# A change to a kernel

A Trainium2 kernel in raw Bass. Each change is traced through the code before it is run; then its result is given, and at the end why.

## The inputs

From the reference program:

~~~python
kernel_name = 'mk_macaron_d2_jaxref_r8_0cad33'
~~~

The reference program's inputs, by name, type and shape:

~~~text
L0_attn_x: float32 [4, 256, 512]
L0_attn_wq: float32 [512, 512]
L0_attn_wk: float32 [512, 128]
L0_attn_wv: float32 [512, 128]
L0_attn_wo: float32 [512, 512]
L0_ffn_gate_w: float32 [8, 512]
L0_ffn_base_w: float32 [512, 512]
L0_ffn_base_b: float32 [512]
L0_ffn_lora_A: float32 [8, 16, 512]
L0_ffn_lora_B: float32 [8, 512, 16]
L1_attn_in_proj_w: float32 [18560, 512]
L1_attn_conv_w: float32 [10240, 1, 4]
L1_attn_conv_b: float32 [10240]
L1_attn_dt_bias: float32 [128]
L1_attn_D: float32 [128]
L1_attn_norm_w: float32 [8192]
L1_attn_out_proj_w: float32 [512, 8192]
L1_ffn_W_gate: float32 [1376, 512]
L1_ffn_W_up: float32 [1376, 512]
L1_ffn_W_down: float32 [512, 1376]
~~~

## The kernel

This version passes the check below. Parts that the changes do not touch are left out, as marked.

~~~python
from contextlib import ExitStack
import numpy as np
import concourse.bass as bass
from concourse import mybir
ALU = mybir.AluOpType
ACT = mybir.ActivationFunctionType
F32 = mybir.dt.float32
F32R = mybir.dt.float32r
BF16 = mybir.dt.bfloat16
AX = mybir.AxisListType
P = 128
B, S, D = 4, 256, 512
KC = D // P
NT = B * S // P
EPS = 1e-5
# ... lines 16 to 18 left out
NH, NKV, HD = 32, 8, 16
NQKV = (NH + 2 * NKV) * HD
F = 1376
NF = -(-F // P)
MH, MP, NG, NST = 128, 64, 8, 128
INTER = MH * MP
TPG = INTER // NG // P
GROUP = INTER // NG
SLOTA, SLOTB = 6, 4
C_ID, C_MASK, C_NEG, C_A, C_IOTA, C_COS, C_SIN = 0, 128, 512, 640, 768, 776, 808
C_POW = 840
C_LOW = 848
C_END = 976
# ... lines 32 to 35 left out
def build(nc, x_in, w0_in, b0_in, lb_in, wqkv_in, wo_in, fa_in, fb_in, ma_in, mb_in, dtw_in, chp_in, cst_in, out):
    ctx = ExitStack()
    top = [-(-nc.sbuf_base // 64) * 64]
    def place(name, shape, dt, at=None):
        size = int(np.prod(shape[1:])) * (2 if dt == BF16 else 4)
        where = top[0] if at is None else at
        t = nc.alloc_sbuf_tensor_at(name, shape, dt, offset=where)
        if at is None:
            top[0] += -(-size // 32) * 32
        assert where + size <= nc.sbuf_usable_end, name
        return t
    x = place("x", [P, NT, D], F32)
    xTh = place("xTh", [P, KC, NT * P], F32R)
    xTl = place("xTl", [P, KC, NT * P], F32R)
    cst = place("cst", [P, C_END], F32)
    chp = place("chp", [P, CP_END], F32)
    work = place("work", [P, 2, D], F32)
# ... lines 53 to 58 stand in the diff
    slotB_at = top[0]
    wBh = place("wBh", [P, SLOTB, 512], F32R)
    wBl = place("wBl", [P, SLOTB, 512], F32R)
    rawA = place("rawA", [P, SLOTA, 512], F32, slotA_at + SLOTA * 512 * 4)
    rawB = place("rawB", [P, SLOTB, 512], F32, slotB_at + SLOTB * 512 * 4)
# ... lines 64 to 123 left out
    oacc = place("oacc", [P, NT, D], F32)
# ... lines 125 to 139 left out
    yTh = place("yTh", [P, 2, NT * P], F32R)
    yTl = place("yTl", [P, 2, NT * P], F32R)
    sq = place("sq", [P, NT * P], F32)
    sqt = place("sqt", [P, 512], F32)
    ss = place("ss", [P, NT], F32)
    rstd = place("rstd", [P, NT], F32)
# ... lines 146 to 148 left out
    ps = ctx.enter_context(nc.psum_tensor("ps", [P, 8, 512], F32))
# ... lines 150 to 152 left out
    ones = cst[:, C_MASK + P:C_MASK + P + 1]
    low = cst[:, C_LOW:C_LOW + P]
    def sem(name):
        return ctx.enter_context(nc.semaphore(name))
# ... lines 157 to 165 left out
    x_new = sem("x_tile_updated")
    ln_var, ln_rstd, ln_norm, ln_tp, ln_hi, ln_lo = (
        sem(n) for n in ("ln_variance", "ln_rstd", "ln_normalized", "ln_transposed", "ln_hi", "ln_lo"))
# ... lines 169 to 173 left out
        sem(n) for n in ("a_projected", "a_v_ready", "a_rope_ready", "a_qk_transposed", "a_qT_ready", "a_kT_ready"))
    a_qh, a_ql, a_kh, a_kl, a_pt2 = (
        sem(n) for n in ("a_q_hi", "a_q_lo", "a_k_hi", "a_k_lo", "a_probsT_second_ready"))
    a_s, a_nm, a_exp, a_rc, a_p, a_tr, a_pt, a_pv, a_ohi, a_olo, a_o = (
        sem(n) for n in ("a_scores", "a_negmax", "a_exp", "a_recip", "a_probs", "a_probs_transposed", "a_probsT_ready",
                         "a_pv", "a_out_hi", "a_out_lo", "a_out_projected"))
    rawA_s = [sem(f"rawA_loaded{i}") for i in range(SLOTA)]
    rawB_s = [sem(f"rawB_loaded{i}") for i in range(SLOTB)]
    A_hi, A_lo, B_hi, B_lo = (sem(n) for n in ("wA_hi", "wA_lo", "wB_hi", "wB_lo"))
    f_gu, f_g, f_h, f_hh, f_hl = (
        sem(n) for n in ("f_gate_up", "f_silu", "f_hidden", "f_hidden_hi", "f_hidden_lo"))
    m_dtp, m_dts, m_dtd, m_dtt, m_dA, m_cst, m_csf, m_end, m_u, m_wdt, m_erow, m_ctt, m_ctok, m_scr = (
        sem(n) for n in ("m_dt_product", "m_dt_act", "m_dt_ready", "m_dt_transposed", "m_dA", "m_cumsum", "m_cs_ready",
                         "m_to_chunk_end", "m_chunk_end_decay", "m_end_weights", "m_start_decay", "m_cs_transposed",
                         "m_cs_tokens", "m_scratch_written"))
    m_dttok = sem("m_dt_tokens")
    m_in, m_acc, m_tap, m_conv, m_gate = (
        sem(n) for n in ("m_in_product", "m_conv_start", "m_conv_taps", "m_conv_silu", "m_gate_silu"))
    m_cb, m_cbm, m_exp, m_s, m_tr, m_xdt = (
        sem(n) for n in ("m_cb_product", "m_cb_masked", "m_exp", "m_s", "m_x_transposed", "m_xdt"))
    m_rows = [sem(f"m_rows_loaded{i}") for i in range(2)]
    m_y, m_yx, m_yg, m_yhi, m_ylo, m_sq, m_ss, m_out, m_osum = (
        sem(n) for n in ("m_y", "m_y_skip", "m_y_gated", "m_y_hi", "m_y_lo", "m_sq", "m_sumsq", "m_out_product",
                         "m_out_summed"))
    m_sqt = sem("m_square")
# ... lines 199 to 204 stand in the diff
    A0M = 2 * 2 * NF
    A0G = A0M + 1
    NA_G = 2 + 2 * TPG
    A0F = A0G + NG * NA_G
    B0G = 2 * NF
    B0F = B0G + NG * TPG
    GCH = 2 * NA_G
    XCH = 4 + 2 * TPG
    OB = 2 * NF
    DN = [0, OB + NT * NG * TPG // 2]
    FREE = 2
# ... lines 216 to 221 stand in the diff
        return (k, t) if t < NT else (k + 1, t - NT)
    def ln_steps(i, k):
        steps = {1 + j: (k, AHEAD + j) for j in range(NT - AHEAD)}
        if i == 0:
            steps.update({NF + 2 + j: (k + 1, j) for j in range(AHEAD)})
        return steps
    block = ctx.enter_context(nc.Block())
    def next_step(v, g):
        return (v + 1, g) if v < TPG - 1 else (0, g + 1)
# ... lines 231 to 243 left out
    def _(sp):
# ... lines 245 to 265 left out
        def load_B(n, src, g=0, per=0):
# ... lines 267 to 269 left out
            elif m >= B0G or per:
                sp.wait_ge(m_out, g * (NT * per // 2) + OB + NT * ((m - B0G) // 2 + 1))
            elif m >= 0:
                sp.wait_ge(m_out, m + 1)
# ... lines 274 to 285 left out
        def mamba_B(i, g):
            src = mb_in[g * TPG + i] if isinstance(g, int) else mb_in[bass.ds(g * TPG + i, 1)].squeeze(0)
            load_B(B0G + i, src, g, TPG)
        def mamba_rows(v, g):
            k = g * TPG + v
            if not (isinstance(k, int) and k < 2):
                sp.wait_ge(m_y, 2 * (k - 1) + FREE)
            h = slice(2 * k, 2 * k + 2) if isinstance(k, int) else bass.ds(2 * k, 2)
            sp.dma_start(eb[:, v % 2, :, :, :], scr[h].partition_broadcast(P)).then_inc(m_rows[v % 2], 16)
# ... lines 295 to 302 stand in the diff
        swiglu_loads(0, 0, True)
        load_A(A0M, dtw_in)
        for i in range(6):
            mamba_A(i, 0)
# ... lines 307 to 312 left out
        sp.wait_ge(m_scr, 32)
        mamba_rows(0, 0)
        step(0, 0)
        for g in range(NG - 1):
# ... lines 317 to 323 stand in the diff
        for t in range(NT):
            sp.wait_ge(x_new, XB[5] + NT + t + 1)
            sp.dma_start(ot[:, t, :], x[:, t, :]).then_inc(out_s, 16)
        sp.wait_ge(out_s, 16 * NT)
    @block.gpsimd
    def _(pool):
        nc.gpsimd.memset(vv[:, :, :, :], 0.0).then_inc(pads, 1)
        def layer_rstd(k, t):
            pool.wait_ge(ln_var, 8 * k + t + 1)
            s = t % 2
            nc.gpsimd.tensor_tensor(brs[:, s:s + 1], brs[:, s:s + 1], cst[:, C_POW:C_POW + 1],
                                    ALU.pow).then_inc(ln_rstd, 1)
# ... lines 336 to 343 left out
        nc.gpsimd.tensor_scalar(bh[:, :], bh[:, :], 0.5, None, ALU.mult).then_inc(const_b, 1)
        pool.wait_ge(const_b, 1)
        def bias(i, k):
# ... lines 347 to 388 left out
        for n in range(16 * B):
# ... lines 390 to 398 left out
            nc.gpsimd.tensor_tensor(sl, sl, r, ALU.mult).then_inc(a_p, 1)
            if b + 1 < B and 3 <= s < 7:
                key_lo(b + 1, s - 3)
        def lo_A(n, g=0, per=0):
            pool.wait_ge(A_hi, g * per + n + 1)
            slot = n % SLOTA
            nc.gpsimd.tensor_tensor(wAl[:, slot, :], rawA[:, slot, :], wAh[:, slot, :].bitcast(F32),
                                    ALU.subtract).then_inc(A_lo, 1)
        def lo_B(n, g=0, per=0):
            pool.wait_ge(B_hi, g * per + n + 1)
            slot = n % SLOTB
            nc.gpsimd.tensor_tensor(wBl[:, slot, :], rawB[:, slot, :], wBh[:, slot, :].bitcast(F32),
                                    ALU.subtract).then_inc(B_lo, 1)
        for t in range(3):
            layer_rstd(2, t)
# ... lines 414 to 422 stand in the diff
                if s + 2 < 2 * NF or i == 0:
                    lo_A(a0 + 2 * (s + 2))
                    lo_A(a0 + 2 * (s + 2) + 1)
                if s + 1 < 2 * NF:
                    lo_B(b0 + s + 1)
                if s == NF and i == 0:
                    layer_rstd(k + 1, 0)
                    layer_rstd(k + 1, 1)
# ... lines 431 to 441 left out
        def square(v, g, p):
            pool.wait_ge(m_yg, 2 * (g * TPG + v) + p + 1 + FREE)
            half = slice(512 * p, 512 * p + 512)
            y = gt[:, v % 2, half]
            if v == 0:
                pool.wait_ge(m_ss, g + FREE)
                nc.gpsimd.tensor_tensor(sq[:, half], y, y, ALU.mult).then_inc(m_sq, 1)
            else:
                k = g * 2 * (TPG - 1) + 2 * (v - 1) + p + 1
                pool.wait_ge(m_sq, 2 * (g * TPG + v) + p + FREE)
                nc.gpsimd.tensor_tensor(sqt[:, :], y, y, ALU.mult).then_inc(m_sqt, 1)
                pool.wait_ge(m_sqt, k)
                nc.gpsimd.tensor_tensor(sq[:, half], sq[:, half], sqt[:, :], ALU.add).then_inc(m_sq, 1)
        def rstd_of(g):
            pool.wait_ge(m_var, g + 1 + FREE)
            nc.gpsimd.tensor_tensor(rstd[:, :], ss[:, :], cst[:, C_POW:C_POW + NT],
                                    ALU.pow).then_inc(m_rstd, 1)
# ... lines 459 to 475 stand in the diff
        pool.sem_inc(m_rstd, FREE)
        step(0, 0, first=True)
        step(1, 0)
        for g in range(NG - 1):
            for v in range(2, TPG):
# ... lines 481 to 489 stand in the diff
        def layer_hi(k, t, bank):
            act.wait_ge(ln_tp, 8 * k + t + 1)
            nc.scalar.activation(xTh[:, :, t * P:(t + 1) * P], ps[:, bank, :].rearrange("p (k t) -> p k t", k=KC),
                                 ACT.Copy).then_inc(ln_hi, 1)
# ... lines 494 to 502 left out
        for j in range(4):
            nc.scalar.activation(negb[:, j, :], cst[:, C_NEG:C_NEG + P], ACT.Copy).then_inc(act_step, 1)
        def hi_A(n, g=0, per=0):
            act.wait_ge(rawA_s[n % SLOTA], g * (16 * per // SLOTA) + after_slot_fill(n, SLOTA))
            nc.scalar.activation(wAh[:, n % SLOTA, :], rawA[:, n % SLOTA, :], ACT.Copy).then_inc(A_hi, 1)
        def hi_B(n, g=0, per=0):
            act.wait_ge(rawB_s[n % SLOTB], g * (16 * per // SLOTB) + after_slot_fill(n, SLOTB))
            nc.scalar.activation(wBh[:, n % SLOTB, :], rawB[:, n % SLOTB, :], ACT.Copy).then_inc(B_hi, 1)
        def experts(i, k):
            for t in range(-1, NT + AHEAD - 1):
# ... lines 513 to 520 left out
                if 0 <= t < NT:
                    act.wait_ge(l0_max, 8 * i + t + 1)
                    nc.scalar.activation(e2[:, t % 2, :], v8[:, t % 2, 0:1], ACT.Exp, bias=v8[:, t % 2, 1:2],
                                         scale=-1.0).then_inc(l0_exp, 1)
# ... lines 525 to 567 left out
        for n in range(N + LAG + 2):
# ... lines 569 to 583 left out
            if n < 16 * B:
# ... lines 585 to 592 left out
                for j in range(4):
                    nc.scalar.activation(probs(n)[:, 0:nk, j, :],
                                         ps[:, bank:bank + nk, j * P:(j + 1) * P], ACT.Exp,
                                         bias=nm[:, n % 2, j:j + 1], scale=HD ** -0.5,
                                         accum_out=sm[:, n % RS, j:j + 1]).then_inc(a_exp, 1)
                if b + 1 < B and 3 <= s < 7:
                    key_hi(b + 1, s - 3)
# ... lines 600 to 608 stand in the diff
                    hi_A(a0 + 2 * (s + 2))
                    hi_A(a0 + 2 * (s + 2) + 1)
                if s + 1 < 2 * NF:
                    hi_B(b0 + s + 1)
# ... lines 613 to 619 left out
                if s >= 2:
                    act.wait_ge(m_out, DN[i] + s - 1)
# ... lines 622 to 657 left out
        def conv_start(g, c, slot):
# ... lines 659 to 663 left out
            nc.scalar.activation(work[:, k % 2, :], ps[:, c % 3, :], ACT.Identity, bias=param(slot, c // 2, 4),
                                 scale=param(slot, c // 2, 3)).then_inc(m_acc, 1)
        def conv_silu(g, c):
            k = conv_index(0, c)
            tile, half = c // 2, slice(512 * (c % 2), 512 * (c % 2) + 512)
# ... lines 669 to 687 left out
        def spans(v, g, p):
            k = g * TPG + v
            act.wait_ge(m_rows[v % 2], 16 * (g * (TPG // 2) + v // 2 + 1))
            for h in range(2):
                for t in range(4 * p, 4 * p + 4):
                    start = gc1[:, t, h:h + 1] if v == 0 else gc0[:, t, 2 * v + h:2 * v + h + 1]
                    last = nc.scalar.activation(eb[:, v % 2, h, t, :], eb[:, v % 2, h, t, :], ACT.Relu, bias=start,
                                                scale=-1.0)
            last.then_inc(m_neg, 1)
        def decay_exp(v, g, p):
            act.wait_ge(m_neg, 2 * (g * TPG + v) + p + 1)
            e = eb[:, v % 2, :, 4 * p:4 * p + 4, :].rearrange("p h t q -> p h (t q)")
            nc.scalar.activation(e, e, ACT.Exp, scale=-1.0).then_inc(m_exp, 1)
        def y_hi(g, v, p):
            k = g * TPG + v
            act.wait_ge(m_yg, 2 * k + p + 1 + FREE)
            act.wait_ge(m_out, g * (NT * TPG // 2) + OB + NT * (v // 2) - 4 + 4 * p)
            half = slice(512 * p, 512 * p + 512)
            nc.scalar.activation(yTh[:, v % 2, half], gt[:, v % 2, half], ACT.Copy,
                                 scale=param(0, 2 + 2 * v, 6)).then_inc(m_yhi, 1)
        def step(v, g, last=False, first=False):
            gn, todo = step_chunks(v, g, last)
            conv = [c for c in todo if c < 4 or (c // 2) % 2 == 0]
            gate = [c for c in todo if c not in conv]
            slot = 0
            tiles = step_tiles(v, last)
            if v == 0:
                act.wait_ge(m_yhi, 2 * g * TPG + FREE)
            for i in tiles[:len(tiles) // 2]:
                hi_A(A0G + i, g, NA_G)
            if v == 0:
# ... lines 719 to 736 stand in the diff
            conv_start(gn, conv[1], slot)
            for i in tiles[len(tiles) // 2:]:
                hi_A(A0G + i, g, NA_G)
            if len(conv) > 2:
                conv_silu(gn, conv[0])
                conv_start(gn, conv[2], slot)
                conv_silu(gn, conv[1])
# ... lines 744 to 753 left out
            else:
# ... lines 755 to 757 left out
                y_hi(g, v, 0)
            gate_silu(gn, gate[0])
            if len(conv) == 2:
                y_hi(g, v, 1)
            gate_silu(gn, gate[1])
            decay_exp(*vn, 0)
            decay_exp(*vn, 1)
# ... lines 765 to 770 stand in the diff
        conv_start(0, 1, 1)
        for a in range(2):
            act.wait_ge(m_dtt, a + 1)
            nc.scalar.activation(dtt[:, 4 * a:4 * a + 4, :], ps[:, 6 + a, :].rearrange("p (t h) -> p t h", t=4),
# ... lines 775 to 808 left out
        act.sem_inc(m_yhi, FREE)
        step(0, 0, first=True)
        step(1, 0, first=True)
        for g in range(NG - 1):
            for v in range(2, TPG):
# ... lines 814 to 821 stand in the diff
        count = [0]
        def link(ins):
            count[0] += 1
            ins.then_inc(dve_step, 1)
            dve.wait_ge(dve_step, count[0])
        def layer_stats(k, t):
            s = t % 2
            if k == 0:
                dve.wait_ge(x_in_s[t], 16)
            else:
                dve.wait_ge(x_new, XB[k] + t + 1)
            link(nc.vector.bn_stats(bst[:, s, :], x[:, t, :]))
            link(nc.vector.bn_aggr(bmv[:, s, :], bst[:, s, :]))
            nc.vector.tensor_scalar(brs[:, s:s + 1], bmv[:, s, 1:2], EPS, None, ALU.add).then_inc(ln_var, 1)
        def layer_norm(k, t):
            s = t % 2
            dve.wait_ge(ln_rstd, 8 * k + t + 1)
            if 8 * k + t >= 2:
                dve.wait_ge(ln_tp, 8 * k + t - 1)
            nc.vector.tensor_scalar(work[:, s, :], x[:, t, :], bmv[:, s, 0:1], brs[:, s:s + 1],
                                    ALU.subtract, ALU.mult).then_inc(ln_norm, 1)
        def layer_lo(k, t, bank):
            dve.wait_ge(ln_hi, 8 * k + t + 1)
            cols = slice(t * P, (t + 1) * P)
            nc.vector.tensor_tensor(xTl[:, :, cols], ps[:, bank, :].rearrange("p (k t) -> p k t", k=KC),
                                    xTh[:, :, cols].bitcast(F32), ALU.subtract).then_inc(ln_lo, 1)
        def layer(k, first, end, bank, update=None):
            for t in range(first, end + 2):
                if update and t < NT:
                    update(t)
                if t < NT:
                    layer_stats(k, t)
                if first <= t - 1 < NT:
                    layer_norm(k, t - 1)
                if t - 2 >= first:
                    layer_lo(k, t - 2, bank + t % 2)
# ... lines 858 to 943 left out
        def attention():
# ... lines 945 to 962 left out
            for n in range(N + LAG + 4):
# ... lines 964 to 993 left out
                if n >= LAG + 4 and (n - LAG - 4) % 8 == 7:
                    t = (n - LAG - 4) // 8
                    dve.wait_ge(a_o, t + 1)
                    nc.vector.tensor_tensor(x[:, t, :], ps[:, 0, :], x[:, t, :], ALU.add).then_inc(x_new, 1)
        attention()
# ... lines 999 to 1014 stand in the diff
                    dve.wait_ge(f_hl, n - 1)
                nc.vector.tensor_tensor(hs[:, n % 2, :], ps[:, 2 * (n % 2) + 1, :], gs[:, n % 2, :],
                                        ALU.mult).then_inc(f_h, 1)
                if s in steps:
                    layer_lo(*steps[s], 2 - 2 * (n % 2))
# ... lines 1020 to 1032 left out
                if s % NF == NF - 1:
                    dve.wait_ge(m_out, DN[i] + s + 1)
# ... lines 1035 to 1058 left out
        def taps(g, c, which=(1, 2, 3)):
            n, k = conv_index(g, c), conv_index(0, c)
            acc = work[:, k % 2, :].rearrange("p (b l) -> p b l", b=2)
            src = ps[:, c % 3, :].rearrange("p (b l) -> p b l", b=2)
            for j in which:
                if j == 1:
                    dve.wait_ge(m_acc, n + 1)
                else:
                    dve.wait_ge(m_tap, 3 * n + j - 1)
                nc.vector.scalar_tensor_tensor(out=acc[:, :, j:S], in0=src[:, :, 0:S - j],
                                               scalar=param(g, c // 2, 3 - j), in1=acc[:, :, j:S],
                                               op0=ALU.mult, op1=ALU.add).then_inc(m_tap, 1)
# ... lines 1071 to 1076 left out
        def scale_x(v, g, p):
            k = g * TPG + v
            dve.wait_ge(m_tr, 2 * k + p + 1)
            h = slice(2 * k, 2 * k + 2) if isinstance(g, int) else bass.ds(2 * k, 2)
            src = ps[:, TBANK[p], :].rearrange("p (t h d) -> p t h d", t=4, h=2)
            nc.vector.tensor_tensor(xdt[:, 4 * p:4 * p + 4, :].rearrange("p t (h d) -> p t h d", h=2), src,
                                    dtt[:, 4 * p:4 * p + 4, h].unsqueeze(3).to_broadcast([P, 4, 2, MP]), ALU.mult)
            nc.vector.tensor_tensor(xo[:, 2 * p:2 * p + 2, :].rearrange("p t (h d) -> p t h d", h=2), src[:, 0:4:2],
                                    wdt[:, 2 * p:2 * p + 2, h].unsqueeze(3).to_broadcast([P, 2, 2, MP]),
                                    ALU.mult).then_inc(m_xdt, 1)
        def decay_off(v, g, p):
            k = g * TPG + v
            dve.wait_ge(m_rows[v % 2], 16 * (g * (TPG // 2) + v // 2 + 1))
            if v == 0:
                dve.wait_ge(m_cbm, B * (g + 1))
            e = eb[:, v % 2, :, NT + 2 * p:NT + 2 * p + 2, :].rearrange("p h t q -> p h (t q)")
            w = cbO[:, 2 * p:2 * p + 2, :].rearrange("p t q -> p (t q)")
            nc.vector.tensor_tensor(e, e, w.unsqueeze(1).to_broadcast([P, 2, 2 * P]), ALU.mult)
        def decay(v, g, p):
            dve.wait_ge(m_exp, 2 * (g * TPG + v) + p + 1)
            e = eb[:, v % 2, :, 4 * p:4 * p + 4, :].rearrange("p h t q -> p h (t q)")
            w = cbD[:, 4 * p:4 * p + 4, :].rearrange("p t q -> p (t q)")
            nc.vector.tensor_tensor(e, e, w.unsqueeze(1).to_broadcast([P, 2, 4 * P]), ALU.mult).then_inc(m_s, 1)
        def skip(g, v, p):
            k = 2 * (g * TPG + v) + p
            half = slice(512 * p, 512 * p + 512)
            dve.wait_ge(m_y, k + 1 + FREE)
            nc.vector.scalar_tensor_tensor(out=xc[:, v % 2, half], in0=xc[:, v % 2, half],
                                           scalar=param(g, 2 + 2 * v, 5), in1=ps[:, YBANK[p], :], op0=ALU.mult,
                                           op1=ALU.add).then_inc(m_yx, 1)
        def gate(g, v, p):
            k = 2 * (g * TPG + v) + p
            half = slice(512 * p, 512 * p + 512)
            dve.wait_ge(m_yx, k + 1 + FREE)
            dve.wait_ge(m_gate, k + 1)
            nc.vector.tensor_tensor(gt[:, v % 2, half], xc[:, v % 2, half], gt[:, v % 2, half],
                                    ALU.mult).then_inc(m_yg, 1)
        def y_lo(g, v, p):
            half = slice(512 * p, 512 * p + 512)
            dve.wait_ge(m_yhi, 2 * (g * TPG + v) + p + 1 + FREE)
            nc.vector.scalar_tensor_tensor(out=yTl[:, v % 2, half], in0=gt[:, v % 2, half],
                                           scalar=param(g, 2 + 2 * v, 6), in1=yTh[:, v % 2, half].bitcast(F32),
                                           op0=ALU.mult, op1=ALU.subtract).then_inc(m_ylo, 1)
        def update(g, t):
            if t % 4 == 0:
                dve.wait_ge(m_rstd, g + 1 + FREE)
            dve.wait_ge(m_osum, 32 * g + 24 + t + 1 + FREE)
            nc.vector.scalar_tensor_tensor(out=x[:, t, :], in0=oacc[:, t, :], scalar=rstd[:, t:t + 1],
                                           in1=x[:, t, :], op0=ALU.mult, op1=ALU.add).then_inc(x_new, 1)
        def evacuate(v, g, t):
            j = v // 2
            done = 8 * j + t + 1
            dve.wait_ge(m_out, g * (NT * TPG // 2) + OB + done)
            if j == 0:
                if not (isinstance(g, int) and g == 0):
                    update(g - 1, t)
                    dve.wait_ge(x_new, g * NT + XB[4] + t + 1)
                nc.vector.tensor_copy(oacc[:, t, :], ps[:, OBANK[t % 3], :]).then_inc(m_osum, 1)
            else:
                dve.wait_ge(m_osum, 32 * g + done - 8 + FREE)
                nc.vector.tensor_tensor(oacc[:, t, :], ps[:, OBANK[t % 3], :], oacc[:, t, :],
                                        ALU.add).then_inc(m_osum, 1)
        def mean_square(g, bank):
# ... lines 1140 to 1157 stand in the diff
                if v == 0:
                    mean_square(g - 1, 4)
            skip(g, v, 0)
            gate(g, v, 0)
            skip(g, v, 1)
            gate(g, v, 1)
            if len(conv) > 2:
                taps(gn, conv[2])
            y_lo(g, v, 0)
            if len(conv) > 2:
                taps(gn, conv[3])
            y_lo(g, v, 1)
            if len(conv) > 2:
                taps(gn, conv[4])
# ... lines 1172 to 1191 stand in the diff
        nc.vector.tensor_tensor(dA[:, :, :], dtt[:, :, :],
                                cst[:, C_A:C_A + MH].unsqueeze(1).to_broadcast([P, NT, MH]),
                                ALU.mult).then_inc(m_dA, 1)
        dve.wait_ge(m_u, 1)
        nc.vector.tensor_tensor(wdt[:, :, :], wdt[:, :, :], dtt[:, 0:NT:2, :], ALU.mult).then_inc(m_wdt, 1)
        for c in range(2, 6):
            taps(0, c)
        for b in range(B):
            mask_cb(0, b)
        dve.sem_inc(m_yg, FREE)
        dve.sem_inc(m_ylo, FREE)
        dve.sem_inc(m_yx, FREE)
        dve.sem_inc(m_osum, FREE)
# ... lines 1205 to 1209 left out
        decay(0, 0, 0)
        decay(0, 0, 1)
        step(0, 0, first=True)
        step(1, 0)
        step(2, 0)
        for g in range(NG - 1):
            for v in range(3, TPG):
# ... lines 1217 to 1224 stand in the diff
        def mm(o, l, r, start, end, **kw):
            return nc.tensor.matmul(o, l, r, start=start, stop=end, **kw)
        def product(o, lh, ll, rh, rl, start=True, end=True, **kw):
            passes = [(a, b) for l, r in ((lh, rh), (lh, rl), (ll, rh)) for a, b in zip(l, r)]
            for n, (a, b) in enumerate(passes):
                last = mm(o, a, b, start and n == 0, end and n == len(passes) - 1, **kw)
            return last
        def layer_transpose(k, t, bank, single):
            pe.wait_ge(ln_norm, 8 * k + t + 1)
            need = 8 * k + t + (0 if single else -1)
            if need >= 1:
                pe.wait_ge(ln_lo, need)
            for kc in range(KC):
                last = nc.tensor.transpose(ps[:, bank, kc * P:(kc + 1) * P], work[:, t % 2, kc * P:(kc + 1) * P], ident)
            last.then_inc(ln_tp, 1)
        def xT(t):
            cols = slice(t * P, (t + 1) * P)
# ... lines 1242 to 1286 left out
        def attention():
# ... lines 1288 to 1321 left out
            for n in range(N + LAG + 3):
# ... lines 1323 to 1340 left out
                if n >= LAG + 1 and (n - LAG - 1) % 4 == 3 and n - LAG - 1 < N:
# ... lines 1342 to 1349 left out
                    for q, (kc, par) in enumerate(terms):
                        for j in range(4):
                            cols = slice(HD, 3 * HD) if par == 0 else slice(0, 2 * HD)
# ... lines 1353 to 1369 left out
                if n >= LAG + 3 and (n - LAG - 3) % 8 == 7:
                    t = (n - LAG - 3) // 8
                    pe.wait_ge(a_olo, 2 * t + 2)
                    if t >= 1:
                        pe.wait_ge(x_new, XB[2] + t)
# ... lines 1375 to 1379 left out
        def wA(n):
            s = n % SLOTA
            v = [w[:, s, :].rearrange("p (k c) -> p k c", k=KC) for w in (wAh, wAl)]
            return [v[0][:, kc, :] for kc in range(KC)], [v[1][:, kc, :] for kc in range(KC)]
# ... lines 1384 to 1392 stand in the diff
                    half = s // NF
                    if s % NF == 0:
                        pe.wait_ge(ln_lo, 8 * k + 4 + 4 * half)
# ... lines 1396 to 1400 left out
                    for u in range(2):
# ... lines 1402 to 1404 left out
                        cols = slice(512 * half, 512 * half + 512)
# ... lines 1406 to 1411 left out
                if s >= 1:
                    m = s - 1
                    nb = b0 + m
# ... lines 1415 to 1419 left out
                    for q in range(4):
                        cols = slice(q * P, (q + 1) * P)
# ... lines 1422 to 1426 left out
        def in_chunk(g, c):
            tile, half = c // 2, c % 2
# ... lines 1429 to 1442 left out
            cols = slice(512 * half, 512 * half + 512)
            return product(ps[:, c % 3, :], wh, wl, [xTh[:, kc, cols] for kc in range(KC)],
                           [xTl[:, kc, cols] for kc in range(KC)])
        def chunk(g, c):
            in_chunk(g, c).then_inc(m_in, 1)
# ... lines 1448 to 1458 left out
        def transposes(v, g, p):
            k = g * TPG + v
            pe.wait_ge(m_conv, g * XCH + 4 + 2 * v + p + 1)
            if not (isinstance(k, int) and k == 0):
                pe.wait_ge(m_yx, 2 * k + p - 1 + FREE)
            for t in range(4):
                cols = slice((4 * p + t) * P, (4 * p + t + 1) * P)
                last = nc.tensor.transpose(ps[:, TBANK[p], t * P:(t + 1) * P], xc[:, v % 2, cols], ident)
            last.then_inc(m_tr, 1)
        def y_products(v, g, p):
# ... lines 1469 to 1471 left out
            pe.wait_ge(m_yx, 2 * k + p - 1 + FREE)
            halves = [(h, slice(MP * h, MP * h + MP)) for h in range(2)]
            for q in range(2):
                b = 2 * p + q
                first, second = slice(q * S, q * S + P), slice(q * S + P, q * S + S)
                for h, rows in halves:
                    mm(ps[rows, YBANK[p], first], xdt[:, 2 * b, rows], eb[:, v % 2, h, 2 * b, :], True, True,
                       tile_position=(0, MP * h))
                for h, rows in halves:
                    mm(ps[rows, YBANK[p], second], xdt[:, 2 * b + 1, rows], eb[:, v % 2, h, 2 * b + 1, :], True, False,
                       tile_position=(0, MP * h))
                for h, rows in halves:
# ... lines 1484 to 1490 stand in the diff
                pe.wait_ge(B_lo, B0G + g * TPG + v + 1)
            pe.wait_ge(m_ylo, 2 * k + half + 1 + FREE)
            for t in range(4 * half, 4 * half + 4):
                if t == 0:
                    pe.wait_ge(m_osum, 32 * g + 8 * j - 1 + FREE)
                elif t in (1, 2):
# ... lines 1497 to 1503 stand in the diff
                cols = slice(t * P, (t + 1) * P)
                last = product(ps[:, OBANK[t % 3], :], [yTh[:, q, cols] for q in range(2)],
                               [yTl[:, q, cols] for q in range(2)], [wBh[:, q, :] for q in nb],
                               [wBl[:, q, :] for q in nb])
                last.then_inc(m_out, 1)
        def sum_squares(g, bank):
            pe.wait_ge(m_sq, 2 * TPG * (g + 1) + FREE)
            pe.wait_ge(m_osum, 32 * g + 24 + 6 + FREE)
            for t in range(NT):
                last = mm(ps[:, bank, t:t + 1], sq[:, t * P:(t + 1) * P], ones, True, True)
# ... lines 1514 to 1523 stand in the diff
                if v == 0:
                    sum_squares(gp, 4)
            y_products(v, g, 0)
# ... lines 1527 to 1546 stand in the diff
        pe.wait_ge(x_new, XB[4] + NT)
        wh, wl = wA(A0M)
        for half in range(2):
            if half:
                for t in range(AHEAD, NT):
                    layer_transpose(4, t, 3 + t % 2, False)
                pe.wait_ge(ln_lo, 40)
            cols = slice(512 * half, 512 * half + 512)
# ... lines 1555 to 1560 left out
        for a in range(2):
            for t in range(4):
                cols = slice((4 * a + t) * P, (4 * a + t + 1) * P)
# ... lines 1564 to 1571 left out
        mm(ps[:, 3, :].rearrange("p (b h) -> p b h", b=B), low, dA[:, 0:NT:2, :], True, True).then_inc(m_end, 1)
# ... lines 1573 to 1585 left out
        pe.sem_inc(m_y, FREE)
        pe.sem_inc(m_ss, FREE)
        transposes(0, 0, 0)
        transposes(0, 0, 1)
        step(0, 0, first=True)
        for g in range(NG - 1):
# ... lines 1592 to 1599 stand in the diff
    c = np.zeros((P, C_END), np.float32)
    i = np.arange(P)
    upper = (i[:, None] <= i[None, :]).astype(np.float32)
    c[:, C_ID:C_ID + P] = np.eye(P, dtype=np.float32)
# ... lines 1604 to 1619 left out
def kernel(**inputs):
# ... lines 1621 to 1643 left out
    tiles = INTER // P
# ... lines 1645 to 1654 left out
    conv = _np.concatenate([cw, cbias], 2)
# ... lines 1656 to 1674 left out
~~~

## The check

Each version is built for the chip and then run in the instruction-level simulator with its race detector on. The run must end, and the outputs must be finite and agree with the reference within bounds. A version can fail by a data race, a semaphore race, a deadlock, NaN or inf, wrong values, a read of memory that it has not written, or a refusal by the build. The simulator fills memory that was never written with NaN and refuses most reads of bytes that still belong to an earlier tile.

## Change 1, to the kernel above

~~~diff
--- before.py
+++ after.py
@@ -53,6 +53,7 @@
     bst = place("bst", [P, 2, 6], F32)
     bmv = place("bmv", [P, 2, 2], F32)
     brs = place("brs", [P, 2], F32)
+    bsh = place("bsh", [P, 2], F32)
     slotA_at = top[0]
     wAh = place("wAh", [P, SLOTA, 512], F32R)
     wAl = place("wAl", [P, SLOTA, 512], F32R)
@@ -199,6 +200,7 @@
     m_neg = sem("m_decay_exponent")
     m_rstd = sem("m_rstd")
     m_var = sem("m_mean_square")
+    ln_shift = sem("ln_shift")
     m_par = sem("m_params")
     out_s = sem("out_stored")
     XB = [0, 0, 8, 16, 24, 24 + NT * NG]
@@ -216,6 +218,8 @@
     OBANK = (7, 3, 4)
     YBANK = (5, 6)
     TBANK = YBANK
+    FBANK = (7, 4, 3, 0, 1, 7, 4, 3)
+    SBANK = (5, 2)
     CBANK = (3, 4)
     AHEAD = 4
     def ln_tile(k, t):
@@ -295,8 +299,7 @@
         def step(v, g, last=False):
             for i in step_tiles(v, last):
                 mamba_A(i, g)
-            if not (last and v == TPG - 1):
-                mamba_rows(*next_step(v, g))
+            mamba_rows(*next_step(v, g))
             if v % 2 == 0 and not (last and v == TPG - 2):
                 mamba_B(v + 2, g)
                 mamba_B(v + 3, g)
@@ -317,7 +320,7 @@
             for v in range(1, TPG):
                 step(v, g)
             step(0, g + 1)
-        for v in range(1, TPG):
+        for v in range(1, TPG - 1):
             step(v, NG - 1, last=True)
         swiglu_loads(A0F, B0F, False)
         ot = out.rearrange("b (c p) d -> p (b c) d", p=P)
@@ -414,9 +417,6 @@
         bias(1, 2)
         def swiglu(i, k, a0, b0):
             steps = ln_steps(i, k)
-            if i == 1:
-                for t in range(AHEAD):
-                    layer_rstd(k, t)
             layer_rstd(k, AHEAD)
             layer_rstd(k, AHEAD + 1)
             for s in range(2 * NF):
@@ -459,17 +459,28 @@
         def step(v, g, last=False, first=False):
             for i in step_tiles(v, last):
                 lo_A(A0G + i, g, NA_G)
-            if v % 2 == 1 and not (last and v == TPG - 1):
+            if v % 2 == 1:
                 lo_B(B0G + v + 1, g, TPG)
                 lo_B(B0G + v + 2, g, TPG)
-            if last and v == TPG - 1:
-                for u in range(4):
-                    lo_A(A0F + u)
-                lo_B(B0F)
             if v == 0 and not first:
                 rstd_of(g - 1)
             square(v, g, 0)
             square(v, g, 1)
+        def last_rstd(p):
+            pool.wait_ge(m_var, NG + p + FREE)
+            tiles = slice(4 * p, 4 * p + 4)
+            nc.gpsimd.tensor_tensor(rstd[:, tiles], ss[:, tiles], cst[:, C_POW:C_POW + 4],
+                                    ALU.pow).then_inc(m_rstd, 1)
+        def finish():
+            for u in range(4):
+                lo_A(A0F + u)
+            lo_B(B0F)
+            square(TPG - 1, NG - 1, 0)
+            last_rstd(0)
+            square(TPG - 1, NG - 1, 1)
+            for t in range(AHEAD):
+                layer_rstd(5, t)
+            last_rstd(1)
         lo_A(A0G + 5)
         pool.sem_inc(m_sq, FREE)
         pool.sem_inc(m_var, FREE)
@@ -481,9 +492,9 @@
                 step(v, g)
             step(0, g + 1)
             step(1, g + 1)
-        for v in range(2, TPG):
+        for v in range(2, TPG - 1):
             step(v, NG - 1, last=True)
-        rstd_of(NG - 1)
+        finish()
         swiglu(1, 5, A0F, B0F)
     @block.scalar
     def _(act):
@@ -600,9 +611,6 @@
         experts(1, 2)
         def swiglu(i, k, a0, b0):
             steps = ln_steps(i, k)
-            if i == 1:
-                for t in range(AHEAD):
-                    layer_hi(k, t, t % 2)
             for s in range(2 * NF):
                 n = 2 * NF * i + s
                 if s + 2 < 2 * NF or i == 0:
@@ -719,18 +727,11 @@
                 fetch_params(0, g)
                 fetch_starts(gc0, g, 2 * TPG)
                 act.wait_ge(m_par, 6 * (g + 1) + 3)
-            elif v == TPG - 1 and not last:
+            elif v == TPG - 1:
                 slot = 1
                 fetch_params(1, g + 1)
                 fetch_starts(gc1, g + 1, 2)
                 act.wait_ge(m_par, 6 * (g + 1) + 6)
-            if last and v == TPG - 1:
-                for u in range(4):
-                    hi_A(A0F + u)
-                hi_B(B0F)
-                y_hi(g, v, 0)
-                y_hi(g, v, 1)
-                return
             vn = next_step(v, g)
             conv_start(gn, conv[0], slot)
             spans(*vn, 0)
@@ -765,6 +766,24 @@
             if v % 2 == 1:
                 hi_B(B0G + v + 1, g, TPG)
                 hi_B(B0G + v + 2, g, TPG)
+        def last_norm(t):
+            a = t % 2
+            act.wait_ge(ln_shift, t + 1)
+            if t >= 2:
+                act.wait_ge(ln_tp, 8 * 5 + t - 1)
+            nc.scalar.activation(work[:, a, :], x[:, t, :], ACT.Identity, bias=bsh[:, a:a + 1],
+                                 scale=brs[:, a:a + 1]).then_inc(ln_norm, 1)
+        def finish():
+            for u in range(4):
+                hi_A(A0F + u)
+            hi_B(B0F)
+            y_hi(NG - 1, TPG - 1, 0)
+            y_hi(NG - 1, TPG - 1, 1)
+            last_norm(0)
+            for t in range(1, AHEAD):
+                last_norm(t)
+                layer_hi(5, t - 1, YBANK[(t - 1) % 2])
+            layer_hi(5, AHEAD - 1, YBANK[(AHEAD - 1) % 2])
         fetch_params(1, 0)
         act.wait_ge(m_par, 2)
         conv_start(0, 0, 1)
@@ -814,8 +833,9 @@
                 step(v, g)
             step(0, g + 1)
             step(1, g + 1)
-        for v in range(2, TPG):
+        for v in range(2, TPG - 1):
             step(v, NG - 1, last=True)
+        finish()
         swiglu(1, 5, A0F, B0F)
     @block.vector
     def _(dve):
@@ -999,16 +1019,15 @@
         experts(1, 2)
         def swiglu(i, k):
             steps = ln_steps(i, k)
-            if i == 1:
-                layer(k, 0, AHEAD, 0, lambda t: update(NG - 1, t))
-                for t in range(AHEAD + 2, NT):
-                    update(NG - 1, t)
-            else:
+            if i == 0:
                 layer_stats(k, AHEAD)
                 layer_norm(k, AHEAD)
                 layer_stats(k, AHEAD + 1)
             for s in range(2 * NF):
                 n = 2 * NF * i + s
+                if i == 1 and s == 1:
+                    for t in range(AHEAD + 2, NT):
+                        update(NG - 1, t)
                 dve.wait_ge(f_g, n + 1)
                 dve.wait_ge(f_gu, 2 * n + 2)
                 if n >= 2:
@@ -1140,18 +1159,65 @@
             dve.wait_ge(m_ss, g + 1 + FREE)
             nc.vector.tensor_scalar(ss[:, :], ps[:, bank, 0:NT], 1.0 / GROUP, EPS, ALU.mult,
                                     ALU.add).then_inc(m_var, 1)
+        def last_mean_square(p):
+            dve.wait_ge(m_ss, NG + p + FREE)
+            nc.vector.tensor_scalar(ss[:, 4 * p:4 * p + 4], ps[:, SBANK[p], 0:4], 1.0 / GROUP, EPS, ALU.mult,
+                                    ALU.add).then_inc(m_var, 1)
+        def last_evacuate(t):
+            done = 24 + t + 1
+            dve.wait_ge(m_out, (NG - 1) * (NT * TPG // 2) + OB + done)
+            dve.wait_ge(m_osum, 32 * (NG - 1) + done - 8 + FREE)
+            nc.vector.tensor_tensor(oacc[:, t, :], ps[:, FBANK[t], :], oacc[:, t, :], ALU.add).then_inc(m_osum, 1)
+        def shift(t):
+            a = t % 2
+            dve.wait_ge(ln_rstd, 8 * 5 + t + 1)
+            if t >= 2:
+                dve.wait_ge(ln_norm, 8 * 5 + t - 1)
+            nc.vector.tensor_scalar(bsh[:, a:a + 1], bmv[:, a, 0:1], brs[:, a:a + 1], -1.0, ALU.mult,
+                                    ALU.mult).then_inc(ln_shift, 1)
+        def finish():
+            g, v = NG - 1, TPG - 1
+            skip(g, v, 0)
+            gate(g, v, 0)
+            skip(g, v, 1)
+            gate(g, v, 1)
+            y_lo(g, v, 0)
+            y_lo(g, v, 1)
+            last_mean_square(0)
+            for t in range(AHEAD):
+                last_evacuate(t)
+                update(g, t)
+                if t >= 1:
+                    shift(t - 1)
+                if t >= 2:
+                    dve.wait_ge(ln_norm, 8 * 5 + t - 1)
+                layer_stats(5, t)
+                if t >= 2:
+                    layer_lo(5, t - 2, YBANK[t % 2])
+            last_evacuate(4)
+            shift(3)
+            layer_lo(5, 2, YBANK[0])
+            last_evacuate(5)
+            last_mean_square(1)
+            layer_lo(5, 3, YBANK[1])
+            last_evacuate(6)
+            last_evacuate(7)
+            dve.wait_ge(ln_norm, 8 * 5 + AHEAD)
+            update(g, 4)
+            layer_stats(5, 4)
+            update(g, 5)
+            layer_stats(5, 5)
+            layer_norm(5, 4)
         def step(v, g, last=False, first=False):
             gn, todo = step_chunks(v, g, last)
             conv = [c for c in todo if c < 4 or (c // 2) % 2 == 0]
-            more = not (last and v == TPG - 1)
             drain = v % 2 == 0 and not first
             before = (v - 1, g) if v else (TPG - 1, g - 1)
-            if more:
-                taps(gn, conv[0])
-                taps(gn, conv[1], (1,))
-                if drain:
-                    evacuate(*before, 4)
-                taps(gn, conv[1], (2, 3))
+            taps(gn, conv[0])
+            taps(gn, conv[1], (1,))
+            if drain:
+                evacuate(*before, 4)
+            taps(gn, conv[1], (2, 3))
             if drain:
                 for t in range(5, NT):
                     evacuate(*before, t)
@@ -1172,20 +1238,16 @@
                 taps(gn, conv[5])
                 for b in range(B):
                     mask_cb(gn, b)
-            if more:
-                vn = next_step(v, g)
-                decay_off(*vn, 0)
-                decay_off(*vn, 1)
-                scale_x(*vn, 0)
-                scale_x(*vn, 1)
+            vn = next_step(v, g)
+            decay_off(*vn, 0)
+            decay_off(*vn, 1)
+            scale_x(*vn, 0)
+            scale_x(*vn, 1)
             if v % 2 == 1:
-                for t in range(4 if more else NT):
+                for t in range(4):
                     evacuate(v, g, t)
-            if more:
-                decay(*vn, 0)
-                decay(*vn, 1)
-            else:
-                mean_square(g, 5)
+            decay(*vn, 0)
+            decay(*vn, 1)
         taps(0, 0)
         taps(0, 1)
         dve.wait_ge(m_dttok, 2)
@@ -1217,8 +1279,9 @@
                 step(v, g)
             for v in range(3):
                 step(v, g + 1)
-        for v in range(3, TPG):
+        for v in range(3, TPG - 1):
             step(v, NG - 1, last=True)
+        finish()
         swiglu(1, 5)
     @block.tensor
     def _(pe):
@@ -1384,9 +1447,10 @@
         def swiglu(i, k, a0, b0):
             steps = ln_steps(i, k)
             if i == 1:
-                for t in range(AHEAD):
-                    layer_transpose(k, t, t % 2, False)
-            pe.wait_ge(x_new, XB[k] + NT)
+                pe.wait_ge(m_osum, 32 * NG + FREE)
+                pe.wait_ge(m_var, NG + 1 + FREE)
+            else:
+                pe.wait_ge(x_new, XB[k] + NT)
             for s in range(2 * NF + 1):
                 n = 2 * NF * i + s
                 if s < 2 * NF:
@@ -1484,7 +1548,7 @@
                     last = mm(ps[rows, YBANK[p], second], xo[:, b, rows], eb[:, v % 2, h, NT + b, :], False, True,
                               tile_position=(0, MP * h))
             last.then_inc(m_y, 1)
-        def out_products(v, g, half, end=False):
+        def out_products(v, g, half):
             k, j = g * TPG + v, v // 2
             nb = [(B0G + v - 1) % SLOTB, (B0G + v) % SLOTB]
             if half == 0:
@@ -1497,7 +1561,7 @@
                     pe.wait_ge(m_osum, 32 * g + 8 * j + FREE)
                     if v == 1 and t == 2:
                         pe.wait_ge(m_var, g + FREE)
-                    if v == TPG - 1 and not end:
+                    if v == TPG - 1:
                         pe.wait_ge(m_cbm, B * (g + 2))
                 else:
                     pe.wait_ge(m_osum, 32 * g + 8 * j + t - 2 + FREE)
@@ -1514,10 +1578,8 @@
             last.then_inc(m_ss, 1)
         def step(v, g, last=False, first=False):
             gn, todo = step_chunks(v, g, last)
-            more = not (last and v == TPG - 1)
-            if more:
-                chunk(gn, todo[0])
-                chunk(gn, todo[1])
+            chunk(gn, todo[0])
+            chunk(gn, todo[1])
             if v % 2 == 0 and not first:
                 vp, gp = (v - 1, g) if v else (TPG - 1, g - 1)
                 out_products(vp, gp, 1)
@@ -1527,20 +1589,61 @@
             y_products(v, g, 1)
             for c in todo[2:7]:
                 chunk(gn, c)
-            if v == TPG - 1 and more:
+            if v == TPG - 1:
                 bc(gn, 0)
                 bc(gn, 1)
                 chunk(gn, todo[7])
                 bc(gn, 2)
                 bc(gn, 3)
-            if more:
-                transposes(*next_step(v, g), 0)
-                transposes(*next_step(v, g), 1)
+            transposes(*next_step(v, g), 0)
+            transposes(*next_step(v, g), 1)
             if v % 2 == 1:
-                out_products(v, g, 0, not more)
-            if not more:
-                out_products(v, g, 1)
-                sum_squares(g, 5)
+                out_products(v, g, 0)
+        def last_out(t, vs):
+            cols = slice(t * P, (t + 1) * P)
+            nb = [(B0G + v) % SLOTB for v in vs]
+            return product(ps[:, FBANK[t], :], [yTh[:, v % 2, cols] for v in vs], [yTl[:, v % 2, cols] for v in vs],
+                           [wBh[:, q, :] for q in nb], [wBl[:, q, :] for q in nb], vs[0] == TPG - 2, vs[-1] == TPG - 1)
+        def last_squares(p):
+            pe.wait_ge(m_sq, 2 * TPG * NG - 1 + p + FREE)
+            if p == 0:
+                pe.wait_ge(m_yx, 2 * TPG * NG - 1 + FREE)
+            else:
+                pe.wait_ge(m_gate, 2 * TPG * NG)
+            for t in range(4):
+                last = mm(ps[:, SBANK[p], t:t + 1], sq[:, (4 * p + t) * P:(4 * p + t + 1) * P], ones, True, True)
+            last.then_inc(m_ss, 1)
+        def finish():
+            g, v = NG - 1, TPG - 1
+            k, osum = g * TPG + v, 32 * (NG - 1) + 24 + FREE
+            pe.wait_ge(B_lo, B0G + k)
+            pe.wait_ge(m_ylo, 2 * k - 1 + FREE)
+            pe.wait_ge(m_osum, osum)
+            for t in range(3):
+                last_out(t, (v - 1,))
+            pe.wait_ge(m_tap, 3 * NG * XCH)
+            last_out(3, (v - 1,))
+            y_products(v, g, 0)
+            y_products(v, g, 1)
+            pe.wait_ge(m_ylo, 2 * k + FREE)
+            pe.wait_ge(m_gate, 2 * k + 1)
+            last_out(4, (v - 1,))
+            last_squares(0)
+            pe.wait_ge(B_lo, B0G + k + 1)
+            pe.wait_ge(m_ylo, 2 * k + 1 + FREE)
+            for t in range(4):
+                last_out(t, (v,)).then_inc(m_out, 1)
+            pe.wait_ge(m_ylo, 2 * k + 2 + FREE)
+            last_out(4, (v,)).then_inc(m_out, 1)
+            pe.wait_ge(m_var, NG + FREE)
+            layer_transpose(5, 0, YBANK[0], False)
+            last_squares(1)
+            for t in range(5, NT):
+                pe.wait_ge(m_osum, osum + t - 4)
+                last_out(t, (v - 1, v)).then_inc(m_out, 1)
+                if t == 5:
+                    pe.wait_ge(m_yx, 2 * TPG * NG + FREE)
+                layer_transpose(5, t - 4, YBANK[(t - 4) % 2], False)
         pe.wait_ge(A_lo, A0M + 1)
         pe.wait_ge(ln_lo, 8 * 4 + AHEAD)
         chunk(0, 0)
@@ -1592,8 +1695,9 @@
             for v in range(1, TPG):
                 step(v, g)
             step(0, g + 1)
-        for v in range(1, TPG):
+        for v in range(1, TPG - 1):
             step(v, NG - 1, last=True)
+        finish()
         swiglu(1, 5, A0F, B0F)
     ctx.close()
 def constants():
~~~

### Trace

1. Hunks in order.
 - `bsh` [P,2] is new in SBUF, and semaphore `ln_shift` is new. `FBANK = (7, 4, 3, 0, 1, 7, 4, 3)` and `SBANK = (5, 2)` are new.
 - SP: rows are always fetched, and the last group stops at v=6.
 - Pool: the i==1 `layer_rstd` loop goes; `last_rstd` and `finish` come in (`rstd`, `ss`, `sq`, m_rstd, m_sq, ln_rstd).
 - ACT: the i==1 `layer_hi` loop and the v=7 branch go; `last_norm` and `finish` come in (`work`, `bsh`, `brs`, ln_norm, ln_hi).
 - DVE: `last_mean_square`, `last_evacuate`, `shift` and `finish` come in; updates 6 and 7 move to s==1.
 - PE: x_new wait replaced for i==1; `end` dropped; `last_out`, `last_squares` and `finish` come in (banks 7,4,3,0,1,5,6,2).

2. Constants: NT=8, TPG=8, NG=8, NF=11, XCH=20, OB=22, FREE=2, XB[5]=88. For the final step g=7, v=7, k=63.

3. SP. `next_step(6,7)` is (7,7), so the rows for v=7 are fetched at v=6 and nothing is fetched past them. Whether `step_tiles(7, True)` was empty is in lines left out. B0F=86 takes slot 2. `load_B` then waits for m_out 22+8*31=270, which is what `out_products(5,7,1)` leaves. B0F+2 takes slot 0 and waits for 278, the total after eight increments in `finish`. The counts agree.

4. PE opening. Are banks 7, 4, 3 free? `osum` = 224+24+2 = 250, the value after all evacuations of v=5, so bank 7, 3 and 4 output reads are over. Bank 0 last held c=33 (33%3=0), a conv chunk; `m_tap` 3*8*20=480 closes its taps. Bank 1 held c=34, a gate chunk; `m_gate` 2k+1=127 is its first half. Bank 2 held c=35; `m_gate` 128 stands in `last_squares(1)`. These chunk numbers follow from NA_G=18 and the visible `(c // 2) % 2` rule.

5. Accumulation. `last_out(t,(6,))` has start true and stop false; `last_out(t,(7,))` has start false and stop true. Tiles 0 to 4 lie in five different banks, and tiles 5 to 7 run as whole groups. The Trainium skill's PSUM page says a start clears the whole bank's bits on the quadrants written; no other start hits 7, 4, 3, 0 or 1 in between, since y_products writes 5 and 6, and the squares write 5 and 2. Tile 5 in bank 7 waits m_osum 251 (tile 0 read), tile 6 waits 252, tile 7 waits 253. Those close.

6. Bank 5. `last_squares(0)` needs `m_yx` 127+2=129, so skip half 0 has read it, and `m_sq` 129, so sq columns 0 to 511 are done. `layer_transpose(5,0)` in bank 5 follows `m_var` 10, so the mean-square read is done. Bank 6 gets its first transpose after `m_yx` 130. Later transposes wait `ln_lo` 8*5+t-1, for t=1 40, t=2 41, t=3 42, which frees the bank two tiles back.

7. Is there a cycle? Pool `last_rstd(0)` needs m_var 10, from DVE `last_mean_square(0)`, from m_ss 10, from PE `last_squares(0)`, from Pool `square(7,7,0)`, issued earlier. PE `layer_transpose(5,0)` needs ln_norm 41, from ACT, from `shift(0)`, which DVE issues after evacuating tiles 0 and 1; PE has issued five increments of m_out by then. At DVE t=3, `layer_lo(5,1)` needs ln_tp 42, which PE issues after tile 5, needing only m_osum 251. `shift(3)` stands after `last_evacuate(4)`, before PE needs ln_norm 44. ACT alternates `last_norm(t)` with `layer_hi(t-1)`, and `last_norm(3)` needs ln_tp 42 only. No cycle appears.

8. Layer-norm slots. `brs`/`bmv` slot a is rewritten by `layer_stats(5,t)` after ln_norm 40+t-1, so ACT's scale read of t-2 has ended. `shift` waits likewise before rewriting `bsh`. `work` slot a waits ln_tp 40+t-1. `bsh` is written before ln_shift t+1, which ACT awaits. The arithmetic is x*rstd - mean*rstd, correct. The [P,1] operands in SBUF are legal scale and bias.

9. `rstd`. Before the change one instruction wrote all eight columns. Now:
 - `last_rstd(0)`: columns 0 to 3, m_rstd goes from 7+2=9 to 10.
 - `last_rstd(1)`: columns 4 to 7, m_rstd goes to 11.
 The reader is `update`, unchanged: `if t % 4 == 0: dve.wait_ge(m_rstd, g + 1 + FREE)`. For g=7, t=0 it waits 10, right. For t=4 it again waits 10, already met by the first half. Value 11 is awaited nowhere in printed lines. The question is whether another edge puts `last_rstd(1)` before `update(7,4)`.

10. Follow the edges into DVE ahead of `update(g, 4)`. The last wait is `ln_norm` 44, from `last_norm(3)`, from ln_shift 4, from ln_rstd 44, from Pool `layer_rstd(5,3)`. Pool's order is `for t in range(AHEAD): layer_rstd(5, t)` and then `last_rstd(1)`, so that chain reaches only the instruction before it. m_ss and m_var run toward Pool, not back. `layer_lo(5,3)` comes through ACT and PE, neither of which waits m_rstd. The next Pool signal, ln_rstd 45, is awaited in `layer_norm(5,4)`, after updates 4 and 5. So Pool's write of `rstd[:, 4:8]` and DVE's read `scalar=rstd[:, t:t + 1]` at t=4 and 5 are unordered. Engines are ordered only by semaphores, by the architecture page of the Trainium skill.

11. Updates 6 and 7 at s==1 come after `layer_norm(5,4)`'s wait on ln_rstd 45, which Pool raises after `last_rstd(1)` in its queue; the exposed reads are 4 and 5. If the read came early it would take group 6's rstd, finite but wrong.

12. Remaining places. PE's swiglu entry waits m_osum 258 and m_var 11, the totals after tile 7 and the second mean square, so banks are free. Where `layer_stats(5,6)` stands in DVE's swiglu is left out; it must follow update 6 at s==1, and no printed line shows otherwise.

13. Weighing: the banks, slots and queue orders close. The missing edge of steps 9 and 10 exists on every schedule, and a race detector should name it whatever the timing. Wrong values would need Pool to be late, so they rank second. The forecast is a data race on `rstd` columns 4 to 7 between Pool's `last_rstd(1)` and DVE's `update(7, 4)`.

Verdict before the run: it fails with a data race (chance of passing: 5 in 100).

### Result

The version failed with a data race.

~~~text
RaceCondition: Single-core race (core 0)
WRITE(rstd_132) without proper synchronization with prior op READ(rstd_132) which is DVE instruction #2598, but this WRITE is only synchronized with DVE instructions through #2594.
Prior Instruction I-13467 : DVE TensorScalarPtr wait:S[m_out_summed]>=255 out=[dt.float32@x_49_set+2048:[[4096, 128], [1, 512]]] in=[dt.float32@oacc_113_set+2048:[[4096, 128], [1, 512]], dt.float32@rstd_132_set+4:[[8, 128], [1, 1]], dt.float32@x_49_set+2048:[[4096, 128], [1, 512]]] op0=AluOpType.mult reverse0=False op1=AluOpType.add reverse1=False apply_transpose=False is_tensor_scalar_addr=False is_scalar_tensor_tensor=True is_tensor_tensor_scan=False negate_second_output=False  update:S[x_tile_updated]++1
Current Instruction I-2546 :  PL TensorTensor wait:S[m_mean_square]>=11 out=[dt.float32@rstd_132_set+4:[[8, 128], [1, 4]]] in=[dt.float32@ss_131_set+4:[[8, 128], [1, 4]], dt.float32@cst_52_set+840:[[976, 128], [1, 4]]] op=AluOpType.pow  update:S[m_rstd]++1
~~~

## Trying a fix

Steps 9 and 10 found this fault. The message's write at `rstd` offset 4, behind m_mean_square 11, is `last_rstd(1)`; the read of `rstd` offset 4, waiting m_out_summed 255 with `x` at 2048, is `update(g, 4)`. DVE must wait for m_rstd 11 there.

~~~diff
--- before.py
+++ after.py
@@ -1204,4 +1204,5 @@
             last_evacuate(7)
             dve.wait_ge(ln_norm, 8 * 5 + AHEAD)
+            dve.wait_ge(m_rstd, NG + 1 + FREE)
             update(g, 4)
             layer_stats(5, 4)
~~~

m_rstd reaches 9 after group 6, 10 after `last_rstd(0)` and 11 after `last_rstd(1)`, so the new wait orders both columns' reads and later updates 5 to 7. No cycle arises: Pool needs ln_var 44 and m_var 11, both raised by DVE earlier in `finish`. The remaining risk is a second fault in left-out lines of the last `swiglu`, such as where tile 6's statistics are taken; that weighs modestly. Chance of passing: 87 in 100.

The patched version passed the check.

The pass confirms that the edge from `last_rstd(1)` to `update(g, 4)` was the one missing in the check; the patched version was not run on a chip. The wait cures the fault and adds no more order than the data needs. Updates 6 and 7 follow on the same queue, and no other printed place needs mending.

## Why change 1 failed

Engines are ordered only through semaphores, as the Trainium skill's architecture page states, so a read on another engine needs a wait, or a chain of waits, that reaches the write that brings its data. Before the change one instruction wrote all eight columns, and m_rstd 10 covered every update of the last group.

A chip would be exposed too: where DVE arrives first, tiles 4 and 5 are scaled by the previous group's rstd.

The trace in hindsight. Steps 9 and 10 decided it, and both hold. Step 11's order, the read ahead of the write, is the one that the message shows.

Step 7 says "only" twice too often. Ahead of ln_tp 42, PE also waits in `finish` for m_sq 130, m_gate 128, m_yx 130, ln_norm 42 and ln_lo 40, and `last_norm(3)` also waits for ln_shift 4. None of these closes a cycle.

Steps 3, 4 and 12 rested partly on left-out lines: `step_tiles`, the chunk numbers that `step_chunks` gives, and the place of `layer_stats(5,6)`. The patched version's pass settles the doubts of steps 3 to 8 and 12 for the check alone.

To carry over. When one write guarded by a counting semaphore is split into two, recompute the count that each reader waits for, and follow any other wait back to see whether it reaches the second write or only the instruction before it.
